# Expert phase of the feed-forward: the group loop on ScalarE, VectorE and TensorE split into named stages, with a hand-written order for the first groups

A Trainium2 kernel in raw Bass, reviewed for correctness before it was run.

## The reference

~~~python
import numpy as np
import jax
import jax.numpy as jnp
def _softmax(x, axis=-1):
    return jax.nn.softmax(x, axis=axis)
def _gelu(x):
    return jax.nn.gelu(x, approximate=True)
def _silu(x):
    return jax.nn.silu(x)
def _sigmoid(x):
    return jax.nn.sigmoid(x)
def _layernorm(x, axis=-1, eps=1e-05):
    m = jnp.mean(x, axis=axis, keepdims=True)
    v = jnp.var(x, axis=axis, keepdims=True)
    return (x - m) / jnp.sqrt(v + eps)
def _scatter_add(tgt, idx, src, axis=0):
    return tgt.at[idx].add(src)
def _segment_sum(src, seg, n):
    return jax.ops.segment_sum(src, seg, n)
kernel_name = 'mk_xattn_ffn_d1_seqx_r8_2a81ad'
def setup_inputs(seed: int=0):
    np.random.seed(seed)
    _w = jnp.asarray
    def _rec_inputs():
        import jax
        import jax.numpy as jnp
        _rk = jax.random.key(seed)
        x = -0.0003929 + 0.9999 * jax.random.normal(jax.random.fold_in(_rk, 1), (128, 64, 128), jnp.float32)
        _lenS = 64 - jax.random.randint(jax.random.fold_in(_rk, 7), (128,), 0, max(1, 64 // 4) + 1, jnp.int32)
        _lenS2 = 64 - jax.random.randint(jax.random.fold_in(_rk, 8), (128,), 0, max(1, 64 // 4) + 1, jnp.int32)
        _ctx_1024P = jax.random.normal(jax.random.fold_in(_rk, 11), (128, 16, 128), jnp.float32)
        _ctx_1024c = jax.random.dirichlet(jax.random.fold_in(_rk, 511), 0.3 * jnp.ones((16,), jnp.float32), (128, 64))
        _ctx_1024t = jnp.einsum('bsk,bkd->bsd', _ctx_1024c, _ctx_1024P)
        _ctx_1024t = _ctx_1024t * jax.lax.rsqrt(jnp.mean(jnp.square(_ctx_1024t)) + 1e-12) * 0.953939
        ctx_1024 = 2.81802e-05 + 1.00001 * (_ctx_1024t + 0.3 * jax.random.normal(jax.random.fold_in(_rk, 611), (128, 64, 128), jnp.float32))
        return (x, ctx_1024)
    x, ctx_1024 = _rec_inputs()
    def _L0_xattn_setup():
        import jax, jax.numpy as jnp
        import numpy as np
        NUM_HEADS = 16
        EPS = 1e-12
        def _l2_normalize(x):
            n = jnp.sqrt(jnp.sum(x * x, axis=-1, keepdims=True))
            return x / jnp.maximum(n, EPS)
        key = jax.random.key(seed)
        ks = jax.random.split(key, 9)
        B, L, S, D = (4, 512, 512, 128)
        s = 1.0 / np.sqrt(D)
        return {'q': jax.random.normal(ks[0], (B, L, D), jnp.float32), 'k': jax.random.normal(ks[1], (B, S, D), jnp.float32), 'v': jax.random.normal(ks[2], (B, S, D), jnp.float32), 'Wq': jax.random.normal(ks[3], (D, D), jnp.float32) * s, 'bq': jax.random.normal(ks[4], (D,), jnp.float32) * 0.01, 'Wk': jax.random.normal(ks[5], (D, D), jnp.float32) * s, 'bk': jax.random.normal(ks[6], (D,), jnp.float32) * 0.01, 'Wv': jax.random.normal(ks[7], (D, D), jnp.float32) * s, 'bv': jax.random.normal(ks[8], (D,), jnp.float32) * 0.01}
    _L0_xattn_all = _L0_xattn_setup()
    _L0_xattn_in = {k: v for k, v in _L0_xattn_all.items() if k in ('Wq', 'bq', 'Wk', 'bk', 'Wv', 'bv')}
    del _L0_xattn_all
    def _L0_ffn_setup():
        import jax, jax.numpy as jnp
        import numpy as np
        import math
        B, S, H, I, E = (4, 256, 128, 512, 8)
        TOP_K = 2
        CAPACITY_FACTOR = 1.25
        key = jax.random.key(seed)
        k1, k2, k3, k4, k5 = jax.random.split(key, 5)
        x = jax.random.normal(k1, (B, S, H), dtype=jnp.float32)
        W_router = jax.random.normal(k2, (E, H), dtype=jnp.float32) * (1.0 / math.sqrt(H))
        b_router = jnp.zeros((E,), dtype=jnp.float32)
        experts_inter = jax.random.normal(k3, (E, H, I), dtype=jnp.float32) * 0.02
        experts_out = jax.random.normal(k4, (E, I, H), dtype=jnp.float32) * 0.02
        return {'x': x, 'W_router': W_router, 'b_router': b_router, 'experts_inter': experts_inter, 'experts_out': experts_out}
    _L0_ffn_all = _L0_ffn_setup()
    _L0_ffn_in = {k: v for k, v in _L0_ffn_all.items() if k in ('W_router', 'b_router', 'experts_inter', 'experts_out')}
    del _L0_ffn_all
    return {'x': x, 'ctx_1024': ctx_1024, 'L0_xattn_Wq': _L0_xattn_in['Wq'], 'L0_xattn_bq': _L0_xattn_in['bq'], 'L0_xattn_Wk': _L0_xattn_in['Wk'], 'L0_xattn_bk': _L0_xattn_in['bk'], 'L0_xattn_Wv': _L0_xattn_in['Wv'], 'L0_xattn_bv': _L0_xattn_in['bv'], 'L0_ffn_W_router': _L0_ffn_in['W_router'], 'L0_ffn_b_router': _L0_ffn_in['b_router'], 'L0_ffn_experts_inter': _L0_ffn_in['experts_inter'], 'L0_ffn_experts_out': _L0_ffn_in['experts_out']}
def reference(x, ctx_1024, L0_xattn_Wq, L0_xattn_bq, L0_xattn_Wk, L0_xattn_bk, L0_xattn_Wv, L0_xattn_bv, L0_ffn_W_router, L0_ffn_b_router, L0_ffn_experts_inter, L0_ffn_experts_out):
    import jax
    import jax.numpy as jnp
    def _L0_xattn_ref(q, k, v, Wq, bq, Wk, bk, Wv, bv):
        import jax, jax.numpy as jnp
        import numpy as np
        NUM_HEADS = 16
        EPS = 1e-12
        def _l2_normalize(x):
            n = jnp.sqrt(jnp.sum(x * x, axis=-1, keepdims=True))
            return x / jnp.maximum(n, EPS)
        B = q.shape[0]
        H = NUM_HEADS
        qp = q @ Wq.T + bq
        kp = k @ Wk.T + bk
        vp = v @ Wv.T + bv
        def split(x):
            Bx, T, D = x.shape
            return x.reshape(Bx, T, H, D // H).transpose(0, 2, 1, 3)
        qh = split(qp)
        kh = _l2_normalize(split(kp))
        vh = _l2_normalize(split(vp))
        kv = jnp.einsum('bhsi,bhsj->bhij', kh, vh)
        xh = jnp.einsum('bhli,bhij->bhlj', qh, kv)
        Bx, Hh, L, I = xh.shape
        return xh.transpose(0, 2, 1, 3).reshape(Bx, L, Hh * I)
    def _L0_ffn_ref(x, W_router, b_router, experts_inter, experts_out):
        import jax, jax.numpy as jnp
        import numpy as np
        import math
        B, S, H, I, E = (4, 256, 128, 512, 8)
        TOP_K = 2
        CAPACITY_FACTOR = 1.25
        b, s, h = x.shape
        e = experts_inter.shape[0]
        T = b * s
        capacity = math.ceil(T / e * CAPACITY_FACTOR)
        x_flat = x.reshape(T, h)
        logits = x_flat @ W_router.T + b_router
        weights_flat = jax.nn.softmax(logits, axis=-1)
        top_vals, top_idx = jax.lax.top_k(weights_flat, TOP_K)
        topk_flat = jnp.zeros_like(weights_flat).at[jnp.arange(T)[:, None], top_idx].set(top_vals)
        routing_mask = (topk_flat > 0).astype(jnp.int32)
        order = jnp.argsort(-routing_mask, axis=0, stable=True)
        sorted_mask = jnp.take_along_axis(routing_mask, order, axis=0)
        sorted_mask = sorted_mask[:capacity]
        sorted_idx = order[:capacity]
        used_tokens = (sorted_idx * sorted_mask).reshape(-1)
        mask_flat = sorted_mask.reshape(-1).astype(x.dtype)
        inputs_tokens = x_flat[used_tokens] * mask_flat[:, None]
        inputs_tokens = inputs_tokens.reshape(capacity, e, h)
        inputs_weights = jnp.take_along_axis(topk_flat, sorted_idx, axis=0)
        hmid = jnp.einsum('ceh,ehi->cei', inputs_tokens, experts_inter)
        hmid = jax.nn.relu(hmid)
        out = jnp.einsum('cei,eih->ceh', hmid, experts_out)
        out = out * inputs_weights[:, :, None]
        combined = jnp.zeros((T, h), dtype=x.dtype).at[used_tokens].add(out.reshape(-1, h))
        return combined.reshape(b, s, h)
    x = x + _L0_xattn_ref(_layernorm(x, axis=-1), ctx_1024, ctx_1024, L0_xattn_Wq, L0_xattn_bq, L0_xattn_Wk, L0_xattn_bk, L0_xattn_Wv, L0_xattn_bv)
    x = x + _L0_ffn_ref(_layernorm(x, axis=-1), L0_ffn_W_router, L0_ffn_b_router, L0_ffn_experts_inter, L0_ffn_experts_out)
    return x
_drawn_inputs = setup_inputs
def setup_inputs(seed=0):
    import zlib
    import numpy as np
    out = dict(_drawn_inputs(seed))
    spreads = {'L0_ffn_b_router': (0.0, 0.8)}
    factors = {'L0_xattn_bq': 5.568,
     'L0_xattn_bk': 3.337,
     'L0_xattn_bv': 3.334,
     'L0_ffn_W_router': 8.0,
     'L0_ffn_experts_inter': 8.0,
     'L0_ffn_experts_out': 8.0}
    for name, (base, spread) in spreads.items():
        noise = np.random.default_rng([zlib.crc32(name.encode()), seed]).standard_normal(out[name].shape)
        drawn = base * np.exp(spread * noise) if base else spread * noise
        out[name] = jnp.asarray(drawn.astype(out[name].dtype))
    for name, factor in factors.items():
        out[name] = (out[name] * factor).astype(out[name].dtype)
    return out
~~~

## The kernel before

This version passed the check below.

Parts that the change does not touch are left out, as marked.

~~~python
import concourse.bass as bass
from concourse import mybir
from contextlib import ExitStack
F32 = mybir.dt.float32
F32R = mybir.dt.float32r
BF16 = mybir.dt.bfloat16
I32 = mybir.dt.int32
U32 = mybir.dt.uint32
ALU = mybir.AluOpType
ACT = mybir.ActivationFunctionType
AX = mybir.AxisListType
P = 128
BATCHES, SEQ, D = 128, 64, 128
HEADS, HD = 16, 8
EXPERTS, INNER, TOP_K = 8, 512, 2
TOKENS = BATCHES * SEQ
CAPACITY = -(-TOKENS * 5 // (EXPERTS * 4))
TILES = TOKENS // P
G = 4
CHUNKS = TILES // G
TOK = G * P
SLOTS = EXPERTS * CAPACITY
SLOT_TILES = CAPACITY // P
ROW_GATE, ROW_TOKEN, ROW = D, D + EXPERTS, D + EXPERTS + 8
NO_SLOT = 16384.0
LN_EPS, L2_EPS = 1e-5, 1e-12
RING = 4
ROWS_RING = 8
PLACES_RING = 4
IT = INNER // P
DUO = 2 * G
DUOS = CHUNKS // 2
PAIR = 2
GROUPS = SLOT_TILES // PAIR
ALL_GROUPS = EXPERTS * GROUPS
PG = PAIR * P
STEPS = range(-1, CHUNKS + 4)
# ... lines 38 to 44 left out
class Local:
    def __init__(self, engine, sem):
        self.engine, self.sem, self.count, self.named = engine, sem, 0, {}
    def add(self, instruction, name=None):
        instruction.then_inc(self.sem, 1)
        self.count += 1
        self.named[name] = self.count
    def wait(self, name=None):
        self.engine.wait_ge(self.sem, self.named[name] if name else self.count)
def build(nc, x, ctx_t, wq_t, bq, wkv_t, bkv, wr_t, br, w_in, w_out, out, slots):
    with ExitStack() as stack:
        def sb(name, shape, dt=F32):
            return stack.enter_context(nc.sbuf_tensor(name, shape, dt))
        def sem(name):
            return stack.enter_context(nc.semaphore(name))
# ... lines 60 to 135 left out
        ps0, ps1, ps2, ps3 = [stack.enter_context(nc.psum_tensor(f"ps{i}", [P, 1024], F32)) for i in range(4)]
# ... lines 137 to 143 left out
        ps_count = ps3[:, 912:912 + EXPERTS]
        def turned(t):
            e, g = t // GROUPS, t % GROUPS
            u = e * (GROUPS + 1) + g + (g >= 2)
# ... lines 148 to 190 left out
        def _(sp):
# ... lines 192 to 204 left out
            def load_weights(e):
                par = e % 2
                sp.dma_start(wi_sb[:, par, :], w_in[e]).then_inc(weights_loaded[par], 16)
                sp.dma_start(wo_sb[:, par, :].rearrange("p (t h) -> p t h", t=IT),
                             w_out[e].rearrange("(t p) h -> p t h", p=P)).then_inc(weights_loaded[par], 16)
            def load_slots(e):
                par = e % 2
                sp.dma_start(xg[:, par, 0:PAIR, :], slots_e[e][:, 0:PAIR, :]).then_inc(xg_begun[par], 16)
                sp.dma_start(xg[:, par, PAIR:SLOT_TILES, :], slots_e[e][:, PAIR:SLOT_TILES, :]) \
                    .then_inc(xg_loaded[par], 16)
            sp.dma_start(bkv_sb[:, :], bkv.rearrange("(a d) -> a d", a=1).broadcast_to([P, 2 * D])) \
                .then_inc(kv_consts_loaded, 16)
# ... lines 217 to 232 left out
            load_slots(0)
            sp.wait_ge(xg_loaded[0], 16)
            load_slots(1)
            for e in range(2, EXPERTS):
                sp.wait_ge(weights_low, 2 * (e - 2) + 2)
                load_weights(e)
                after(sp, group_turned, (e - 2) * GROUPS + GROUPS - 1)
# ... lines 240 to 242 left out
        def _(pool):
# ... lines 244 to 251 left out
            pool.memset(eps_sb[:, :], LN_EPS)
            order.wait()
            order.add(pool.affine_select(out=ident[:, :], in_=ident[:, :], compare_op=ALU.not_equal, fill=1.0,
                                         base=0, pattern=[[-1, P]], channel_multiplier=1))
            pool.affine_select(out=centre[:, :], in_=centre[:, :], compare_op=ALU.not_equal, fill=1.0 - 1.0 / D,
                               base=0, pattern=[[-1, P]], channel_multiplier=1)
            order.add(pool.affine_select(out=head_mask[:, :], in_=head_mask[:, :], compare_op=ALU.is_ge, fill=0.0,
                                         base=0, pattern=[[-HD, HEADS], [0, HD]], channel_multiplier=1))
            order.wait()
            pool.affine_select(out=head_mask[:, :], in_=head_mask[:, :], compare_op=ALU.is_ge, fill=0.0,
                               base=HD - 1, pattern=[[HD, HEADS], [0, HD]], channel_multiplier=-1)
            pool.affine_select(out=before[:, :], in_=before[:, :], compare_op=ALU.is_gt, fill=0.0,
                               base=0, pattern=[[1, P]], channel_multiplier=-1)
            pool.iota(iota8[:, :], pattern=[[1, EXPERTS]], base=0, channel_multiplier=0,
                      allow_small_or_imprecise_dtypes=True)
            pool.iota(slot_base[:, :], pattern=[[CAPACITY, EXPERTS]], base=-int(NO_SLOT), channel_multiplier=0,
                      allow_small_or_imprecise_dtypes=True)
            pool.iota(slot_no[:, :], pattern=[[P, SLOT_TILES]], base=0, channel_multiplier=1,
                      allow_small_or_imprecise_dtypes=True)
            pool.iota(token_no[:, :], pattern=[[P, TILES]], base=0, channel_multiplier=1)
            order.add(pool.iota(token[:, :, :], pattern=[[0, EXPERTS], [0, SLOT_TILES]], base=TOKENS,
                                channel_multiplier=1))
            order.wait()
            pool.drain().then_inc(consts_made, 2)
            def scatter(duo):
                for j in range(DUO * TOP_K):
                    c = 2 * duo + j // (G * TOP_K)
                    pool.indirect_dma_start(
                        slots[:, :], bass.IndirectOffsetOnAxis(ap=place_no[:, duo % PLACES_RING, j:j + 1], axis=0),
                        rows[:, c % ROWS_RING, j // TOP_K % G, :], None, bounds_check=SLOTS - 1, oob_is_err=False,
                    ).then_inc(rows_sent[duo], 16)
            for duo in range(DUOS):
# ... lines 284 to 286 left out
                elif duo < DUOS - 1:
                    after(pool, place_ready, duo)
                    least = pool.value_load(fewest[0:1, duo:duo + 1])
                    with pool.If(least < CAPACITY):
                        scatter(duo)
                        pool.wait_ge(rows_sent[duo], 16 * DUO * TOP_K)
                else:
                    for d in range(DUOS):
                        if not may_be_full(d):
# ... lines 296 to 308 left out
            for e in range(EXPERTS):
                after(pool, gates_made, e)
                if e > 0:
                    pool.wait_ge(rows_added[(e - 1) % 2], 16 * SLOT_TILES * ((e - 1) // 2 + 1))
                for j in range(SLOT_TILES):
                    if j % PAIR == 0:
                        after(pool, y_made, e * GROUPS + j // PAIR)
                    pool.indirect_dma_start(
                        out[:, :], bass.IndirectOffsetOnAxis(ap=token[:, e, j:j + 1], axis=0),
                        y_sb[:, e % 2, j, :], None, compute_op=ALU.add,
                    ).then_inc(rows_added[e % 2], 16)
            for b in range(2):
                pool.wait_ge(rows_added[b], 16 * SLOT_TILES * (EXPERTS // 2))
        @block.scalar
        def _(act):
# ... lines 324 to 331 left out
            def norm1(n):
                after(act, scales_ready, n)
                after(act, x_turned, n - 2)
                for g in range(G):
                    ins = act.activation(xn[:, n % 2, g, :], x_sb[:, n % RING, g, :], ACT.Identity,
                                         scale=inv[:, (n - 1) % ROWS_RING, 0, g:g + 1], bias=shift[:, (n - 1) % 2, g:g + 1])
                ins.then_inc(x_normed, 1)
            def high_part(e, which):
                par = e % 2
                if which == 0:
                    after(act, wi_centred, e)
                    act.copy(wi_hi[:, par, :], centred(e)).then_inc(weights_high, 1)
                else:
                    act.wait_ge(weights_loaded[par], 32 * (e // 2 + 1))
                    act.copy(wo_hi[:, par, :], wo_sb[:, par, :]).then_inc(weights_high, 1)
            for s in STEPS:
                n, l = s + 1, s - 2
                routing = s % 2 == 0 and valid(s - 4)
                if s == 0:
                    act.wait_ge(small_loaded, 16 * 4)
                if s == CHUNKS + 1:
                    for which in range(2):
                        high_part(0, which)
                if valid(s):
                    after(act, kv_projected, s)
                    after(act, norms_ready, s - 1)
                    act.activation(sq[:, :, :, :], ps_kv, ACT.Square).then_inc(kv_squared, 1)
                roots(s)
                if valid(s):
                    after(act, x_turned, s)
                    after(act, q_projected, s - 1)
                    act.copy(xnt[:, :], ps_t).then_inc(xnt_made, 1)
                    after(act, state_summed, s - 2)
                    act.copy(kvb[:, s % 2, :, 1, :], ps_kv[:, :, 1, :]).then_inc(v_made, 1)
                    after(act, norms_ready, s)
                    act.activation(kv_norm[:, :, :, :], ss[:, :, :, :], ACT.Sqrt).then_inc(kv_rooted, 1)
                if routing:
                    after(act, shift_ready, (s - 4) // 2)
                    act.activation(expo[:, :, :], shifted[:, :, :], ACT.Exp).then_inc(exp_ready, 1)
                if valid(s):
                    after(act, q_projected, s)
                    after(act, attended, s - 2)
                    act.activation(qt[:, s % 2, :], ps_q, ACT.Identity, bias=bq_sb[:, :]).then_inc(qt_made, 1)
                if valid(l):
                    after(act, x1_turned, l)
                    after(act, logits_ready, l - 1)
                    act.copy(x1t[:, :], ps_t).then_inc(x1t_made, 1)
                if valid(n):
                    norm1(n)
                if routing and valid(l):
                    act.activation(unused[:, :], eps_sb[:, :], ACT.Sqrt)
            for i in range(-1, ALL_GROUPS + 2):
                t, y = i + 1, i - 2
                if 0 <= y:
                    after(act, down_done, y)
                    after(act, y_turned, y - 2)
                    act.copy(yt[:, y % 2, :], ps3[:, 512 * (y % 2):512 * (y % 2) + PG]).then_inc(yt_made, 1)
                if t < ALL_GROUPS:
                    after(act, group_turned, t)
                    after(act, up_done, t - 2)
                    act.copy(xgt_hi[:, t % 2, :], turned(t)).then_inc(xgt_high, 1)
                if 0 <= i < ALL_GROUPS:
                    after(act, up_done, i)
                    after(act, down_done, i - 2)
                    act.activation(hid_hi[:, i % 2, :], [ps0, ps1][i % 2][:, :], ACT.Relu).then_inc(hid_high, 1)
                if 0 <= y:
                    e = y // GROUPS
                    if y % GROUPS == 0:
                        after(act, gates_made, e)
                        if e >= 2:
                            act.wait_ge(rows_added[e % 2], 16 * SLOT_TILES * (e // 2))
                    after(act, y_turned, y)
                    for q in range(PAIR):
                        j = y % GROUPS * PAIR + q
                        ins = act.activation(y_sb[:, e % 2, j, :],
                                             ps3[:, 512 * (y % 2) + PG + P * q:512 * (y % 2) + PG + P * (q + 1)],
                                             ACT.Copy, scale=gate[:, e % 2, j:j + 1])
                    ins.then_inc(y_made, 1)
                if 0 <= i < ALL_GROUPS and i % GROUPS < 2 and i // GROUPS + 1 < EXPERTS:
                    high_part(i // GROUPS + 1, i % GROUPS)
        @block.vector
        def _(dve):
            order = Local(dve, dve_order)
            order.add(dve.memset(earlier[:, 0, :], 0.0))
            def spread(scalars):
                return scalars.broadcast_to([P, DUO, EXPERTS])
            def stats(n):
                dve.wait_ge(x_loaded[n % RING], 16 * (n // RING + 1))
                for g in range(G):
                    ins = dve.bn_stats(sums[:, (n - 1) % 2, 0, g, :], x_sb[:, n % RING, g, :])
                order.add(ins, "sums 1")
            def means(s):
                order.wait("sums 1" if valid(s + 1) else "sums 2")
                for ln in range(2)[norms_of(s)]:
                    for g in range(G):
                        ins = dve.bn_aggr(mean_var[:, s % 2, ln, g, :], sums[:, s % 2, ln, g, :])
                ins.then_inc(var_ready, 1)
            def invert(s):
                after(dve, std_ready, s + 1)
                order.add(dve.reciprocal(inv[:, s % ROWS_RING, norms_of(s), :], std[:, norms_of(s), :]), "inverse")
            def shift_means(s):
                order.wait("inverse")
                if valid(s + 1):
                    dve.scalar_tensor_tensor(shift[:, s % 2, :], mean_var[:, s % 2, 0, :, 0], -1.0,
                                             inv[:, s % ROWS_RING, 0, :], ALU.mult, ALU.mult).then_inc(scales_ready, 1)
                else:
                    dve.sem_inc(scales_ready, 1)
            def sum_squares(s):
# ... lines 440 to 442 left out
            def guard_norms(s):
                order.wait("squares")
                dve.tensor_scalar(ss[:, :, :, :], ss[:, :, :, :], L2_EPS * L2_EPS, None, ALU.max).then_inc(norms_ready, 1)
            def mask_state(a):
                after(dve, state_summed, a)
# ... lines 448 to 455 left out
            def invert_norms(s):
                order.wait("norms")
                order.add(dve.reciprocal(key_scale[:, :, :], key_scale[:, :, :]), "key scale")
            def scale_keys(s):
                after(dve, state_summed, s - 2)
                after(dve, v_made, s)
                order.wait("key scale")
                dve.tensor_tensor(kvb[:, s % 2, :, 0, :].rearrange("p g (h i) -> p g h i", i=HD),
                                  ps_kv[:, :, 0, :].rearrange("p g (h i) -> p g h i", i=HD),
# ... lines 465 to 482 left out
            def even_step(s):
# ... lines 484 to 498 left out
                if routing:
                    order.wait("scaled")
                    dve.sem_inc(logits_taken, 1)
                    order.add(dve.tensor_tensor(logit[:, :, :], scaled[:, :, :], spread(br_sb[:, None, :]), ALU.add), "logits")
                if valid(n) or valid(l):
                    shift_means(s)
                if routing:
                    order.wait("logits")
                    for g in range(DUO):
                        ins = dve.max(best[:, g, :], logit[:, g, :])
                    order.add(ins, "best")
                if valid(s):
                    sum_squares(s)
                if routing:
                    order.wait("best")
                    dve.tensor_tensor(shifted[:, :, :], logit[:, :, :], spread(best[:, :, 0:1]),
                                      ALU.subtract).then_inc(shift_ready, 1)
                if valid(s):
                    guard_norms(s)
# ... lines 518 to 523 left out
                if routing:
                    order.wait("best numbers")
                    order.add(dve.tensor_tensor(
                        chosen[:, :, :, :], best_no[:, :, 0:TOP_K, None].broadcast_to([P, DUO, TOP_K, EXPERTS]),
# ... lines 528 to 530 left out
                if routing:
                    order.wait("chosen")
                    order.add(dve.tensor_tensor(either[:, :, :], chosen[:, :, 0, :], chosen[:, :, 1, :], ALU.add), "either")
                if valid(s):
# ... lines 535 to 543 left out
                if routing:
                    order.wait("total")
                    order.add(dve.reciprocal(total[:, :], total[:, :]), "inverse total")
            def odd_step(s):
# ... lines 548 to 551 left out
                if routing:
                    order.wait("inverse total")
                    order.add(dve.tensor_tensor(prob[:, :, :], expo[:, :, :], spread(total[:, :, None]), ALU.mult), "prob")
                if valid(n) or valid(l):
                    means(s)
                if routing:
                    order.wait("prob")
                    order.add(dve.tensor_tensor(gates[:, :, :], prob[:, :, :], either[:, :, :], ALU.mult), "gates")
                if valid(n) or valid(l):
                    invert(s)
                if routing:
                    order.wait("gates")
                    dve.tensor_scalar(routed[:, :, :], gates[:, :, :], 0.0, None, ALU.is_gt).then_inc(routed_ready, 1)
                if valid(n) or valid(l):
                    shift_means(s)
                if routing:
                    k = first % ROWS_RING
                    dve.tensor_tensor(rows[:, k:k + 2, :, ROW_GATE:ROW_TOKEN], by_chunk(gates[:, :, :]), inverse2(first),
                                      ALU.mult)
                    after(dve, routed_ready, duo)
# ... lines 572 to 575 left out
                if routing:
                    order.wait("in chunk")
                    ins = dve.tensor_tensor(earlier[:, 1 - duo % 2, :], earlier[:, duo % 2, :], in_chunk[:, :], ALU.add)
                    if duo == DUOS - 1:
                        ins.then_inc(all_earlier, 1)
                    else:
                        order.add(ins, "earlier")
                    dve.tensor_copy(rows[:, k:k + 2, :, ROW_TOKEN].rearrange("p k g -> p (k g)").bitcast(I32),
                                    token_no[:, first * G:first * G + DUO])
                if valid(s):
# ... lines 586 to 588 left out
                if routing:
# ... lines 590 to 592 left out
                    order.add(dve.tensor_tensor(place[:, :, :], ps_rank, spread(slot_base[:, None, :]), ALU.add), "places")
                    if may_be_full(duo) and duo < DUOS - 1:
                        dve.tensor_reduce(fewest[0:1, duo:duo + 1], ps_rank[0:1, 0, :], AX.X, ALU.min)
                if valid(s):
                    norm_products(s)
                if routing:
                    order.wait("places")
                    order.add(dve.tensor_tensor(place[:, :, :], place[:, :, :], fits[:, :, :], ALU.mult), "fitting places")
                if valid(s):
                    invert_norms(s)
                if routing:
                    order.wait("fitting places")
                    dve.sem_inc(rank_taken, 1)
                    order.add(dve.tensor_tensor(
# ... lines 607 to 610 left out
                if routing:
                    order.wait("places by choice")
                    order.add(dve.tensor_reduce(place_f[:, :, :], place_k[:, :, :, :], AX.X, ALU.add), "slots")
                if valid(a):
                    residual(a)
                if routing:
                    order.wait("slots")
                    if duo >= PLACES_RING:
                        dve.wait_ge(rows_sent[duo - PLACES_RING], 16 * DUO * TOP_K)
# ... lines 620 to 623 left out
            def split_biases():
# ... lines 625 to 627 left out
                for r in range(3):
                    order.add(dve.tensor_copy(bkv_part[:, r, :], left[:, :]))
                    order.wait()
                    if r == 0:
                        order.add(dve.tensor_scalar(bkv_rows[:, :], bkv_part[:, r, :], ident[:, r:r + 1], None, ALU.mult))
                    else:
                        order.add(dve.scalar_tensor_tensor(bkv_rows[:, :], bkv_part[:, r, :], ident[:, r:r + 1],
                                                           bkv_rows[:, :], ALU.mult, ALU.add))
                    if r < 2:
                        order.add(dve.tensor_tensor(bkv_rest[:, :], left[:, :], bkv_part[:, r, :], ALU.subtract))
                        order.wait()
                        left = bkv_rest
                order.wait()
                dve.sem_inc(bias_ready, 1)
            def low_part(e, which):
                par = e % 2
                after(dve, weights_high, 2 * e + which)
                if which == 0:
                    dve.tensor_tensor(wi_lo[:, par, :], centred(e), wi_hi[:, par, :].bitcast(F32),
                                      ALU.subtract).then_inc(weights_low, 1)
                else:
                    dve.tensor_tensor(wo_lo[:, par, :], wo_sb[:, par, :], wo_hi[:, par, :].bitcast(F32),
                                      ALU.subtract).then_inc(weights_low, 1)
            for s in STEPS:
                if s == -1:
                    split_biases()
                if s == 0:
                    dve.wait_ge(small_loaded, 16 * 4)
                    dve.wait_ge(wr_turned, 1)
                    dve.tensor_copy(wr_mid[:, :], ps_logit[:, 0, :]).then_inc(wr_ready, 1)
                if s % 2 == 0:
                    even_step(s)
                else:
                    odd_step(s)
                if s == CHUNKS + 1:
                    for which in range(2):
                        low_part(0, which)
            dve.wait_ge(all_summed, 1)
            order.add(dve.tensor_tensor(filled[:, :, :], slot_no[:, None, :].broadcast_to([P, EXPERTS, SLOT_TILES]),
                                        ps_count[:, :, None].broadcast_to([P, EXPERTS, SLOT_TILES]), ALU.is_lt), "filled")
            for i in range(-1, ALL_GROUPS):
                t = i + 1
                if t < ALL_GROUPS:
                    e, par = t // GROUPS, t // GROUPS % 2
                    after(dve, xgt_high, t)
                    dve.tensor_tensor(xgt_lo[:, t % 2, :], turned(t),
                                      xgt_hi[:, t % 2, :].bitcast(F32), ALU.subtract).then_inc(xgt_low, 1)
                    if t % GROUPS == 1:
                        dve.wait_ge(xg_loaded[par], 16 * (e // 2 + 1))
                        if e >= 2:
                            after(dve, y_made, (e - 2) * GROUPS + GROUPS - 1)
                        dve.tensor_copy(gate[:, par, :], xg[:, par, :, ROW_GATE + e])
                        if e == 0:
                            order.wait("filled")
                        dve.copy_predicated(token[:, e, :], filled[:, e, :],
                                            xg[:, par, :, ROW_TOKEN].bitcast(I32)).then_inc(gates_made, 1)
                if 0 <= i:
                    after(dve, hid_high, i)
                    after(dve, down_done, i - 2)
                    dve.scalar_tensor_tensor(hid_lo[:, i % 2, :], [ps0, ps1][i % 2][:, :], 0.0,
                                             hid_hi[:, i % 2, :].bitcast(F32), ALU.max,
                                             ALU.subtract).then_inc(hid_low, 1)
                    if i % GROUPS < 2 and i // GROUPS + 1 < EXPERTS:
                        low_part(i // GROUPS + 1, i % GROUPS)
        @block.tensor
        def _(pe):
            pe.wait_ge(consts_made, 2)
            def centre_wi(e):
                pe.wait_ge(weights_loaded[e % 2], 32 * (e // 2 + 1))
                pe.matmul(centred(e), centre[:, :], wi_sb[:, e % 2, :], start=True, stop=True).then_inc(wi_centred, 1)
            for s in STEPS:
                n, a, l = s + 1, s - 1, s - 2
                routing = s % 2 == 1 and valid(s - 5)
                duo = (s - 5) // 2
                if valid(a):
                    after(pe, kn_made, a)
                    after(pe, v_made, a)
                    after(pe, state_made, a - 1)
                    for g in range(G):
                        for h in range(2):
                            half = slice(SEQ * h, SEQ * (h + 1))
                            ins = pe.matmul(ps_state[:, h, g, :], kvb[half, a % 2, g, 0, :], kvb[half, a % 2, g, 1, :],
                                            start=True, stop=True)
                    ins.then_inc(state_summed, 1)
                if routing:
                    after(pe, routed_ready, duo)
                    pe.matmul(ps_rank, before[:, :], routed[:, :, :], start=True, stop=False)
                    for g in range(1, DUO):
                        pe.matmul(ps_rank[:, g:DUO, :], ones[:, :], routed[:, 0:DUO - g, :], start=False, stop=False)
                    pe.matmul(ps_rank, ones[:, :], earlier[:, duo % 2, None, :].broadcast_to([P, DUO, EXPERTS]),
                              start=False, stop=True).then_inc(rank_ready, 1)
                if s == 0:
                    pe.wait_ge(small_loaded, 16 * 4)
                    pe.matmul(ps_logit[:, 0, :], centre[:, :], wr_sb[:, :], start=True, stop=True).then_inc(wr_turned, 1)
                if valid(s):
                    after(pe, xnt_made, s)
                    after(pe, qt_made, s - 1)
                    pe.matmul(ps_q, wq_sb[:, :], xnt[:, :], start=True, stop=True).then_inc(q_projected, 1)
                if valid(l):
                    after(pe, x1_made, l)
                    after(pe, xnt_made, min(s, CHUNKS - 1))
                    after(pe, x1t_made, l - 1)
                    for g in range(G):
                        ins = pe.transpose(ps_t[:, P * g:P * (g + 1)], rows[:, l % ROWS_RING, g, 0:D], ident[:, :])
                    ins.then_inc(x1_turned, 1)
                if valid(a):
# ... lines 734 to 736 left out
                    for g in range(G):
                        for h in range(2):
                            tokens = slice(P * g + SEQ * h, P * g + SEQ * (h + 1))
                            ins = pe.matmul(ps_o[SEQ * h:SEQ * (h + 1), g, :], qt[:, a % 2, tokens], state[:, h, g, :],
                                            start=True, stop=True)
                    ins.then_inc(attended, 1)
                if s == -1:
                    pe.wait_ge(kv_consts_loaded, 16 * 2)
                    pe.wait_ge(bias_ready, 1)
                if valid(n):
# ... lines 747 to 749 left out
                    for g in range(G):
                        bank = ps0[:, 256 * g:256 * (g + 1)]
                        pe.matmul(bank, ct_sb[:, n % RING, P * g:P * (g + 1)], wkv_sb[:, :], start=True, stop=False)
                        ins = pe.matmul(bank, ones[:, :], bkv_rows[:, :], start=False, stop=True)
                    ins.then_inc(kv_projected, 1)
                if valid(l):
# ... lines 756 to 758 left out
                    if l >= 2:
                        after(pe, logits_taken, (l - 2) // 2)
                    if routing:
                        after(pe, rank_taken, duo)
                    for g in range(G):
                        ins = pe.matmul(ps_logit[:, l % 2 * G + g, :], x1t[:, P * g:P * (g + 1)], wr_mid[:, :],
                                        start=True, stop=True)
                    ins.then_inc(logits_ready, 1)
                if s == CHUNKS:
                    after(pe, kn_made, CHUNKS - 1)
                    after(pe, v_made, CHUNKS - 1)
                    centre_wi(0)
                if s == CHUNKS + 1:
                    after(pe, rank_taken, duo)
                    pe.matmul(ps_last, ones[:, :], earlier[:, 1 - duo % 2, :], start=True, stop=True).then_inc(last_summed, 1)
                if valid(n):
                    after(pe, x_normed, n)
                    if valid(l):
                        after(pe, x1t_made, l)
                    elif valid(s):
                        after(pe, xnt_made, s)
                    for g in range(G):
                        ins = pe.transpose(ps_t[:, P * g:P * (g + 1)], xn[:, n % 2, g, :], ident[:, :])
                    ins.then_inc(x_turned, 1)
            pe.wait_ge(all_earlier, 1)
            after(pe, rank_taken, DUOS - 1)
            pe.matmul(ps_count, ones[:, :], earlier[:, 1 - (DUOS - 1) % 2, :], start=True, stop=True).then_inc(all_summed, 1)
            for i in range(-1, ALL_GROUPS + 2):
                t, m, y = i + 1, i - 1, i - 2
                if t < ALL_GROUPS:
                    e, g = t // GROUPS, t % GROUPS
                    if g < 2:
                        pe.wait_ge((xg_begun, xg_loaded)[g][e % 2], 16 * (e // 2 + 1))
                    if g == 3 and e + 1 < EXPERTS:
                        after(pe, weights_low, 2 * (e + 1))
                    else:
                        after(pe, xgt_low, t - 1 if g == 2 else t - 2)
                    for q in range(PAIR):
                        ins = pe.transpose(turned(t)[:, P * q:P * (q + 1)],
                                           xg[:, e % 2, g * PAIR + q, 0:D], ident[:, :])
                    ins.then_inc(group_turned, 1)
                if 0 <= i < ALL_GROUPS:
                    e, par = i // GROUPS, i // GROUPS % 2
                    if i % GROUPS == 0:
                        after(pe, weights_low, 2 * e + 1)
                    after(pe, xgt_low, i)
                    after(pe, hid_low, i - 2)
                    for k in range(IT):
                        bank = [ps0, ps1][i % 2][:, PG * k:PG * (k + 1)]
                        w_hi, w_lo = (w[:, par, P * k:P * (k + 1)] for w in (wi_hi, wi_lo))
                        pe.matmul(bank, w_hi, xgt_hi[:, i % 2, :], start=True, stop=False)
                        pe.matmul(bank, w_hi, xgt_lo[:, i % 2, :], start=False, stop=False)
                        ins = pe.matmul(bank, w_lo, xgt_hi[:, i % 2, :], start=False, stop=True)
                    ins.then_inc(up_done, 1)
                    if i % GROUPS == 0 and e + 1 < EXPERTS:
                        centre_wi(e + 1)
                if 0 <= y:
                    after(pe, yt_made, y)
                    after(pe, y_made, y - 2)
                    for q in range(PAIR):
                        ins = pe.transpose(ps3[:, 512 * (y % 2) + PG + P * q:512 * (y % 2) + PG + P * (q + 1)],
                                           yt[:, y % 2, P * q:P * (q + 1)], ident[:, :])
                    ins.then_inc(y_turned, 1)
                if 0 <= m < ALL_GROUPS:
                    par = m // GROUPS % 2
                    after(pe, hid_low, m)
                    after(pe, y_made, m - 2)
                    bank = ps3[:, 512 * (m % 2):512 * (m % 2) + PG]
                    for k in range(IT):
                        h_hi, h_lo = (h[:, m % 2, PG * k:PG * (k + 1)] for h in (hid_hi, hid_lo))
                        w_hi, w_lo = (w[:, par, D * k:D * (k + 1)] for w in (wo_hi, wo_lo))
                        pe.matmul(bank, w_hi, h_hi, start=(k == 0), stop=False)
                        pe.matmul(bank, w_hi, h_lo, start=False, stop=False)
                        ins = pe.matmul(bank, w_lo, h_hi, start=False, stop=(k == IT - 1))
                    ins.then_inc(down_done, 1)
def kernel(x, ctx_1024, L0_xattn_Wq, L0_xattn_bq, L0_xattn_Wk, L0_xattn_bk, L0_xattn_Wv, L0_xattn_bv,
           L0_ffn_W_router, L0_ffn_b_router, L0_ffn_experts_inter, L0_ffn_experts_out):
    import numpy as np
    import concourse.bacc as bacc
    from concourse.bass_utils import run_bass_kernel_spmd
    nc = bacc.Bacc("TRN2", target_bir_lowering=False, num_devices=1)
    arrays = {
        "x": np.asarray(x).reshape(TOKENS, D),
        "ctx_t": np.asarray(ctx_1024).reshape(TOKENS, D).T,
        "wq_t": np.asarray(L0_xattn_Wq).T,
        "bq": np.asarray(L0_xattn_bq),
        "wkv_t": np.concatenate([np.asarray(L0_xattn_Wk).T, np.asarray(L0_xattn_Wv).T], axis=1),
        "bkv": np.concatenate([np.asarray(L0_xattn_bk), np.asarray(L0_xattn_bv)]),
        "wr_t": np.asarray(L0_ffn_W_router).T,
        "br": np.asarray(L0_ffn_b_router),
        "w_in": np.asarray(L0_ffn_experts_inter),
        "w_out": np.asarray(L0_ffn_experts_out),
    }
    arrays = {name: np.ascontiguousarray(a) for name, a in arrays.items()}
    drams = [nc.dram_tensor(name + "_dram", a.shape, F32, kind="ExternalInput").ap() for name, a in arrays.items()]
    out = nc.dram_tensor("out_dram", (TOKENS + P, D), F32, kind="ExternalOutput").ap()
    slots = nc.dram_tensor("slots_dram", (SLOTS, ROW), F32).ap()
    build(nc, *drams, out, slots)
    r = run_bass_kernel_spmd(nc, [{name + "_dram": a for name, a in arrays.items()}], core_ids=[0])
    return r.results[0]["out_dram"][0:TOKENS].reshape(BATCHES, SEQ, D)
~~~

## The change

The expert phase runs 40 groups of 256 slots through turn, split, up, relu, down, turn back and gate, with three engines in a software pipeline. The change names each stage as a small function and writes out the first two groups by hand. The first group can therefore run its up projection as soon as its own two slot tiles have arrived, while the rest of the expert's slots are still loading. Preparation of the second expert's weights moves behind the first group's output, and the regular loop takes over from group 2.

~~~diff
--- before.py
+++ after.py
@@ -379,36 +379,52 @@
                 if valid(n):
                     norm1(n)
                 if routing and valid(l):
                     act.activation(unused[:, :], eps_sb[:, :], ACT.Sqrt)
-            for i in range(-1, ALL_GROUPS + 2):
-                t, y = i + 1, i - 2
-                if 0 <= y:
-                    after(act, down_done, y)
-                    after(act, y_turned, y - 2)
-                    act.copy(yt[:, y % 2, :], ps3[:, 512 * (y % 2):512 * (y % 2) + PG]).then_inc(yt_made, 1)
-                if t < ALL_GROUPS:
-                    after(act, group_turned, t)
-                    after(act, up_done, t - 2)
-                    act.copy(xgt_hi[:, t % 2, :], turned(t)).then_inc(xgt_high, 1)
-                if 0 <= i < ALL_GROUPS:
-                    after(act, up_done, i)
-                    after(act, down_done, i - 2)
-                    act.activation(hid_hi[:, i % 2, :], [ps0, ps1][i % 2][:, :], ACT.Relu).then_inc(hid_high, 1)
-                if 0 <= y:
-                    e = y // GROUPS
-                    if y % GROUPS == 0:
-                        after(act, gates_made, e)
-                        if e >= 2:
-                            act.wait_ge(rows_added[e % 2], 16 * SLOT_TILES * (e // 2))
-                    after(act, y_turned, y)
-                    for q in range(PAIR):
-                        j = y % GROUPS * PAIR + q
-                        ins = act.activation(y_sb[:, e % 2, j, :],
-                                             ps3[:, 512 * (y % 2) + PG + P * q:512 * (y % 2) + PG + P * (q + 1)],
-                                             ACT.Copy, scale=gate[:, e % 2, j:j + 1])
-                    ins.then_inc(y_made, 1)
-                if 0 <= i < ALL_GROUPS and i % GROUPS < 2 and i // GROUPS + 1 < EXPERTS:
+            def out_rows(y):
+                after(act, down_done, y)
+                after(act, y_turned, y - 2)
+                act.copy(yt[:, y % 2, :], ps3[:, 512 * (y % 2):512 * (y % 2) + PG]).then_inc(yt_made, 1)
+            def high_rows(t):
+                after(act, group_turned, t)
+                after(act, up_done, t - 2)
+                act.copy(xgt_hi[:, t % 2, :], turned(t)).then_inc(xgt_high, 1)
+            def hidden(i):
+                after(act, up_done, i)
+                after(act, down_done, i - 2)
+                act.activation(hid_hi[:, i % 2, :], [ps0, ps1][i % 2][:, :], ACT.Relu).then_inc(hid_high, 1)
+            def gated(y):
+                e = y // GROUPS
+                if y % GROUPS == 0:
+                    after(act, gates_made, e)
+                    if e >= 2:
+                        act.wait_ge(rows_added[e % 2], 16 * SLOT_TILES * (e // 2))
+                after(act, y_turned, y)
+                for q in range(PAIR):
+                    j = y % GROUPS * PAIR + q
+                    ins = act.activation(y_sb[:, e % 2, j, :],
+                                         ps3[:, 512 * (y % 2) + PG + P * q:512 * (y % 2) + PG + P * (q + 1)],
+                                         ACT.Copy, scale=gate[:, e % 2, j:j + 1])
+                ins.then_inc(y_made, 1)
+            high_rows(0)
+            hidden(0)
+            high_rows(1)
+            hidden(1)
+            out_rows(0)
+            gated(0)
+            high_part(1, 0)
+            high_rows(2)
+            high_part(1, 1)
+            for i in range(2, ALL_GROUPS + 2):
+                if i > 2:
+                    out_rows(i - 2)
+                if i + 1 < ALL_GROUPS:
+                    high_rows(i + 1)
+                if i < ALL_GROUPS:
+                    hidden(i)
+                if i > 2:
+                    gated(i - 2)
+                if i < ALL_GROUPS and i % GROUPS < 2 and i // GROUPS + 1 < EXPERTS:
                     high_part(i // GROUPS + 1, i % GROUPS)
         @block.vector
         def _(dve):
             order = Local(dve, dve_order)
@@ -664,32 +680,44 @@
                         low_part(0, which)
             dve.wait_ge(all_summed, 1)
             order.add(dve.tensor_tensor(filled[:, :, :], slot_no[:, None, :].broadcast_to([P, EXPERTS, SLOT_TILES]),
                                         ps_count[:, :, None].broadcast_to([P, EXPERTS, SLOT_TILES]), ALU.is_lt), "filled")
-            for i in range(-1, ALL_GROUPS):
-                t = i + 1
-                if t < ALL_GROUPS:
-                    e, par = t // GROUPS, t // GROUPS % 2
-                    after(dve, xgt_high, t)
-                    dve.tensor_tensor(xgt_lo[:, t % 2, :], turned(t),
-                                      xgt_hi[:, t % 2, :].bitcast(F32), ALU.subtract).then_inc(xgt_low, 1)
-                    if t % GROUPS == 1:
-                        dve.wait_ge(xg_loaded[par], 16 * (e // 2 + 1))
-                        if e >= 2:
-                            after(dve, y_made, (e - 2) * GROUPS + GROUPS - 1)
-                        dve.tensor_copy(gate[:, par, :], xg[:, par, :, ROW_GATE + e])
-                        if e == 0:
-                            order.wait("filled")
-                        dve.copy_predicated(token[:, e, :], filled[:, e, :],
-                                            xg[:, par, :, ROW_TOKEN].bitcast(I32)).then_inc(gates_made, 1)
-                if 0 <= i:
-                    after(dve, hid_high, i)
-                    after(dve, down_done, i - 2)
-                    dve.scalar_tensor_tensor(hid_lo[:, i % 2, :], [ps0, ps1][i % 2][:, :], 0.0,
-                                             hid_hi[:, i % 2, :].bitcast(F32), ALU.max,
-                                             ALU.subtract).then_inc(hid_low, 1)
-                    if i % GROUPS < 2 and i // GROUPS + 1 < EXPERTS:
-                        low_part(i // GROUPS + 1, i % GROUPS)
+            def low_rows(t):
+                after(dve, xgt_high, t)
+                dve.tensor_tensor(xgt_lo[:, t % 2, :], turned(t), xgt_hi[:, t % 2, :].bitcast(F32),
+                                  ALU.subtract).then_inc(xgt_low, 1)
+            def gates_of(e):
+                par = e % 2
+                dve.wait_ge(xg_loaded[par], 16 * (e // 2 + 1))
+                if e >= 2:
+                    after(dve, y_made, (e - 2) * GROUPS + GROUPS - 1)
+                dve.tensor_copy(gate[:, par, :], xg[:, par, :, ROW_GATE + e])
+                if e == 0:
+                    order.wait("filled")
+                dve.copy_predicated(token[:, e, :], filled[:, e, :],
+                                    xg[:, par, :, ROW_TOKEN].bitcast(I32)).then_inc(gates_made, 1)
+            def low_hidden(i):
+                after(dve, hid_high, i)
+                after(dve, down_done, i - 2)
+                dve.scalar_tensor_tensor(hid_lo[:, i % 2, :], [ps0, ps1][i % 2][:, :], 0.0,
+                                         hid_hi[:, i % 2, :].bitcast(F32), ALU.max,
+                                         ALU.subtract).then_inc(hid_low, 1)
+            low_rows(0)
+            low_hidden(0)
+            low_rows(1)
+            gates_of(0)
+            low_hidden(1)
+            low_part(1, 0)
+            low_part(1, 1)
+            low_rows(2)
+            for i in range(2, ALL_GROUPS):
+                if i + 1 < ALL_GROUPS:
+                    low_rows(i + 1)
+                    if (i + 1) % GROUPS == 1:
+                        gates_of((i + 1) // GROUPS)
+                low_hidden(i)
+                if i % GROUPS < 2 and i // GROUPS + 1 < EXPERTS:
+                    low_part(i // GROUPS + 1, i % GROUPS)
         @block.tensor
         def _(pe):
             pe.wait_ge(consts_made, 2)
             def centre_wi(e):
@@ -782,56 +810,72 @@
                     ins.then_inc(x_turned, 1)
             pe.wait_ge(all_earlier, 1)
             after(pe, rank_taken, DUOS - 1)
             pe.matmul(ps_count, ones[:, :], earlier[:, 1 - (DUOS - 1) % 2, :], start=True, stop=True).then_inc(all_summed, 1)
-            for i in range(-1, ALL_GROUPS + 2):
-                t, m, y = i + 1, i - 1, i - 2
-                if t < ALL_GROUPS:
-                    e, g = t // GROUPS, t % GROUPS
-                    if g < 2:
-                        pe.wait_ge((xg_begun, xg_loaded)[g][e % 2], 16 * (e // 2 + 1))
-                    if g == 3 and e + 1 < EXPERTS:
-                        after(pe, weights_low, 2 * (e + 1))
-                    else:
-                        after(pe, xgt_low, t - 1 if g == 2 else t - 2)
-                    for q in range(PAIR):
-                        ins = pe.transpose(turned(t)[:, P * q:P * (q + 1)],
-                                           xg[:, e % 2, g * PAIR + q, 0:D], ident[:, :])
-                    ins.then_inc(group_turned, 1)
-                if 0 <= i < ALL_GROUPS:
-                    e, par = i // GROUPS, i // GROUPS % 2
-                    if i % GROUPS == 0:
-                        after(pe, weights_low, 2 * e + 1)
-                    after(pe, xgt_low, i)
-                    after(pe, hid_low, i - 2)
-                    for k in range(IT):
-                        bank = [ps0, ps1][i % 2][:, PG * k:PG * (k + 1)]
-                        w_hi, w_lo = (w[:, par, P * k:P * (k + 1)] for w in (wi_hi, wi_lo))
-                        pe.matmul(bank, w_hi, xgt_hi[:, i % 2, :], start=True, stop=False)
-                        pe.matmul(bank, w_hi, xgt_lo[:, i % 2, :], start=False, stop=False)
-                        ins = pe.matmul(bank, w_lo, xgt_hi[:, i % 2, :], start=False, stop=True)
-                    ins.then_inc(up_done, 1)
-                    if i % GROUPS == 0 and e + 1 < EXPERTS:
-                        centre_wi(e + 1)
-                if 0 <= y:
-                    after(pe, yt_made, y)
-                    after(pe, y_made, y - 2)
-                    for q in range(PAIR):
-                        ins = pe.transpose(ps3[:, 512 * (y % 2) + PG + P * q:512 * (y % 2) + PG + P * (q + 1)],
-                                           yt[:, y % 2, P * q:P * (q + 1)], ident[:, :])
-                    ins.then_inc(y_turned, 1)
-                if 0 <= m < ALL_GROUPS:
-                    par = m // GROUPS % 2
-                    after(pe, hid_low, m)
-                    after(pe, y_made, m - 2)
-                    bank = ps3[:, 512 * (m % 2):512 * (m % 2) + PG]
-                    for k in range(IT):
-                        h_hi, h_lo = (h[:, m % 2, PG * k:PG * (k + 1)] for h in (hid_hi, hid_lo))
-                        w_hi, w_lo = (w[:, par, D * k:D * (k + 1)] for w in (wo_hi, wo_lo))
-                        pe.matmul(bank, w_hi, h_hi, start=(k == 0), stop=False)
-                        pe.matmul(bank, w_hi, h_lo, start=False, stop=False)
-                        ins = pe.matmul(bank, w_lo, h_hi, start=False, stop=(k == IT - 1))
-                    ins.then_inc(down_done, 1)
+            def turn_rows(t):
+                e, g = t // GROUPS, t % GROUPS
+                if g < 2:
+                    pe.wait_ge((xg_begun, xg_loaded)[g][e % 2], 16 * (e // 2 + 1))
+                if g == 3 and e + 1 < EXPERTS:
+                    after(pe, weights_low, 2 * (e + 1))
+                else:
+                    after(pe, xgt_low, t - 1 if g == 2 else t - 2)
+                for q in range(PAIR):
+                    ins = pe.transpose(turned(t)[:, P * q:P * (q + 1)],
+                                       xg[:, e % 2, g * PAIR + q, 0:D], ident[:, :])
+                ins.then_inc(group_turned, 1)
+            def up(i):
+                e, par = i // GROUPS, i // GROUPS % 2
+                if i % GROUPS == 0:
+                    after(pe, weights_low, 2 * e + 1)
+                after(pe, xgt_low, i)
+                after(pe, hid_low, i - 2)
+                for k in range(IT):
+                    bank = [ps0, ps1][i % 2][:, PG * k:PG * (k + 1)]
+                    w_hi, w_lo = (w[:, par, P * k:P * (k + 1)] for w in (wi_hi, wi_lo))
+                    pe.matmul(bank, w_hi, xgt_hi[:, i % 2, :], start=True, stop=False)
+                    pe.matmul(bank, w_hi, xgt_lo[:, i % 2, :], start=False, stop=False)
+                    ins = pe.matmul(bank, w_lo, xgt_hi[:, i % 2, :], start=False, stop=True)
+                ins.then_inc(up_done, 1)
+            def turn_back(y):
+                after(pe, yt_made, y)
+                after(pe, y_made, y - 2)
+                for q in range(PAIR):
+                    ins = pe.transpose(ps3[:, 512 * (y % 2) + PG + P * q:512 * (y % 2) + PG + P * (q + 1)],
+                                       yt[:, y % 2, P * q:P * (q + 1)], ident[:, :])
+                ins.then_inc(y_turned, 1)
+            def down(m):
+                par = m // GROUPS % 2
+                after(pe, hid_low, m)
+                after(pe, y_made, m - 2)
+                bank = ps3[:, 512 * (m % 2):512 * (m % 2) + PG]
+                for k in range(IT):
+                    h_hi, h_lo = (h[:, m % 2, PG * k:PG * (k + 1)] for h in (hid_hi, hid_lo))
+                    w_hi, w_lo = (w[:, par, D * k:D * (k + 1)] for w in (wo_hi, wo_lo))
+                    pe.matmul(bank, w_hi, h_hi, start=(k == 0), stop=False)
+                    pe.matmul(bank, w_hi, h_lo, start=False, stop=False)
+                    ins = pe.matmul(bank, w_lo, h_hi, start=False, stop=(k == IT - 1))
+                ins.then_inc(down_done, 1)
+            turn_rows(0)
+            up(0)
+            turn_rows(1)
+            up(1)
+            down(0)
+            turn_back(0)
+            centre_wi(1)
+            for i in range(2, ALL_GROUPS + 2):
+                if i == 2:
+                    turn_rows(2)
+                if i + 1 < ALL_GROUPS:
+                    turn_rows(i + 1)
+                if i < ALL_GROUPS:
+                    up(i)
+                    if i % GROUPS == 0 and i // GROUPS + 1 < EXPERTS:
+                        centre_wi(i // GROUPS + 1)
+                if i > 2:
+                    turn_back(i - 2)
+                if i - 1 < ALL_GROUPS:
+                    down(i - 1)
 def kernel(x, ctx_1024, L0_xattn_Wq, L0_xattn_bq, L0_xattn_Wk, L0_xattn_bk, L0_xattn_Wv, L0_xattn_bv,
            L0_ffn_W_router, L0_ffn_b_router, L0_ffn_experts_inter, L0_ffn_experts_out):
     import numpy as np
     import concourse.bacc as bacc
~~~

## The check

The check is the build for the chip, then a run in the instruction-level simulator with its race detector on. The run must end, and the outputs must be finite and agree with the reference within bounds. The ways it can end:

A. it passes
B. a data race: two accesses to the same memory (SBUF, PSUM or DRAM) that nothing orders, a PSUM bank conflict among them
C. a semaphore race: a wait that different increments can meet, or an increment or clear that is not ordered with a wait and can change what the wait sees
D. deadlock or hang: instructions wait on each other for ever, whether the build finds the cycle, the simulator stops, or the run times out
E. NaN or inf turns up in an output or on the way
F. wrong values: finite, but they differ from the reference by more than the check allows
G. a read of memory that was never written or still holds another tile's data, or an access out of bounds
H. the build refuses the kernel: no space, an operand or instruction that the hardware rules do not allow, or a check of the builder such as low-precision accumulation
I. the chip stops the program with an error

## The review, before the run

The stage bodies keep their waits and operands; only the program order of the opening groups changes. The risks are therefore a wait cycle, an ordering that the old sequence gave for free, or a stage run twice or not at all. Here `GROUPS` is 5 and `ALL_GROUPS` is 40.

**Coverage.**
- TensorE: turns 0, 1, 2, then 3..39. Ups 0..39. Downs 0, then 1..39 (the last at i=40). Turn-backs 0, then 1..39 (the last at i=41). `centre_wi` 1, then 2..7.
- ScalarE: `out_rows` and `gated` 0, then 1..39. `high_rows` 0..2, then 3..39. `hidden` 0..39. `high_part` (1,0), (1,1), then experts 2..7.
- VectorE: `low_rows` and `low_hidden` 0..39, `gates_of` 0..7, `low_part` 1..7.

Every semaphore gets the same increments in the same numbering.

**Wait cycle in the opening.**
- `up(0)` needs `weights_low` ≥ 2 (set in the routing phase) and `xgt_low` ≥ 1. `low_hidden(0)` gives `hid_low` 1.
- `turn_rows(1)` feeds `high_rows(1)`, `low_rows(1)`, `up(1)`, `hidden(1)`.
- `down(0)` needs `hid_low` ≥ 1. `out_rows(0)` then lets `turn_back(0)` go.
- `gated(0)` needs `gates_made` ≥ 1, from `gates_of(0)`, which VectorE runs before `low_hidden(1)`.
- `centre_wi(1)` gives `wi_centred` 2, so `high_part(1, 0)` gives `weights_high` 3 and `low_part(1, 0)` gives `weights_low` 3.
- `low_part(1, 1)` needs `weights_high` 4. ScalarE reaches that after `high_rows(2)`, which needs only `turn_rows(2)`; that needs `xgt_low` ≥ 2, already met.
- `turn_rows(3)` needs `weights_low` ≥ 3, which is met. `up(2)` needs `xgt_low` 3 and `hid_low` 1; `down(1)` needs `hid_low` 2.

There is no cycle. After i=2 all three engines have completed exactly the set that the old loop had completed, and from i=3 the order is identical.

**Transposed rows and centred weights.** The layout of `turned` and `centred` is partly hidden. `u = e * (GROUPS + 1) + g + (g >= 2)` and the waits fit two alternating banks, with centred(1) taking the place after groups 0 and 1.
- Bank A holds turned(0), centred(1), turned(3). `up(0)` waits for `xgt_low` of group 0 before `centre_wi(1)`, and `turn_rows(3)` waits for `low_part(1, 0)`.
- Bank B holds turned(1), turned(2), turned(4), guarded by `xgt_low` t-1 and then t-2. Issuing turns 2 and 3 back to back touches different banks.

**ps3.** `down(0)`, `out_rows(0)`, `turn_back(0)`, `gated(0)` are chained on bank 0, and `down(2)` waits for `y_made` ≥ 1. `ps_count` (columns 912..919, bank 1) is read for `filled` before any `hid_low`, and `down(1)` waits for `hid_low` 2.

**ps0 and ps1.** `up(i)` waits `hid_low` of i-2. For groups 0 and 1, `xgt_low` comes after all routing work on VectorE and ScalarE.

**Reused SBUF.** `xgt_hi` and `xgt_lo` are protected by `up_done` t-2, `hid_hi` and `hid_lo` by `down_done` i-2, `yt` by `y_turned` y-2. The parity-1 weights are first used here. `load_weights(3)` waits `weights_low` ≥ 4, after the last reader of expert 1's raw weights.

**Slots.** `up(0)` and `hidden(0)` can now run before `xg_loaded[0]`, but they use only tiles 0 and 1, covered by `xg_begun[0]`. Later tiles are read after `turn_rows(1)` or `gates_of(0)` waits for `xg_loaded[0]`. Refilling `xg` parity 0 requires `group_turned` 5. That turn waits for `xgt_low` 3, and `low_rows(2)` still follows `gates_of(0)`, so the gate reads are done.

**Numerics and build.** Operands, accumulation flags, tile shapes and dtypes are unchanged. No other matmul comes between the start and stop of an up or down group.

The least trusted place is the handover from expert 0 to expert 1: `centre_wi(1)`, turns 2 and 3, and the two low parts. The bank map there is inferred, and an SBUF alias in the omitted allocations cannot be excluded. The visible waits close it under the only map that fits the version before.

A 92%, B 3%, C 1%, D 2%, E 0.3%, F 0.7%, G 0.5%, H 0.4%, I 0.1%.

Forecast: A

## The result

The version passed the check. It also gave the right result on a Trainium2 chip.

## Which parts matter

Each of these was run through the same check:

- the change without its part at lines 383 to 410 (from `for i in range(-1, ALL_GROUPS + 2):`) of the kernel before: deadlocked ("DeadlockException: Deadlock detected! / simulate(): machine quiescent with 27 timeline(s) still parked — deadlock: /   core 0 I-1393: parked on SemWait { wait: SyncWait { sync_type: semaphore, id: 172, ant_name: Some("wi_centred"), wait_mode: sem_ge_imm, wait_value: Some(2), wait_reg: None }, receive_overhead_ns: 8 }")
- the change without its part at lines 668 to 691 (from `for i in range(-1, ALL_GROUPS):`) of the kernel before: passed the check
- the change without its part at lines 786 to 833 (from `for i in range(-1, ALL_GROUPS + 2):`) of the kernel before: deadlocked ("DeadlockException: Deadlock detected! / simulate(): machine quiescent with 16 timeline(s) still parked — deadlock: /   core 0 I-1398: parked on SemWait { wait: SyncWait { sync_type: semaphore, id: 185, ant_name: Some("y_turned"), wait_mode: sem_ge_imm, wait_value: Some(1), wait_reg: None }, receive_overhead_ns: 8 }")

## Why

The change reorders stages on three queues and leaves their waits alone. What must hold is that the new opening orders form no cycle and keep each reuse of memory ordered. `ALL_GROUPS` is 40 and `GROUPS` is 5.

**The opening as written.**
- TensorE runs `down(0)`, `turn_back(0)`, `centre_wi(1)`, then `turn_rows(2)` and `turn_rows(3)` in trip i=2.
- ScalarE runs `out_rows(0)`, `gated(0)`, `high_part(1, 0)`, `high_rows(2)`, `high_part(1, 1)`.
- `turn_back(0)` needs `out_rows(0)`, `gated(0)` needs `turn_back(0)`, and `high_part(1, 0)` needs `centre_wi(1)`.
- `low_part(1, 0)` follows `high_part(1, 0)`. It gives `weights_low` 3, which `turn_rows(3)` awaits through `after(pe, weights_low, 2 * (e + 1))`.

Every arrow points forward on both queues.

**ScalarE's old order with the other two new (deadlock).** In the old loop `high_part(1, 0)` ends trip i=0, and the yt copy of group 0 comes later, in trip i=2. On TensorE `turn_back(0)` stands before `centre_wi(1)`. ScalarE stops at `high_part(1, 0)`, waiting for `wi_centred` 2, which `centre_wi(1)` gives. TensorE stops at `turn_back(0)`, waiting for `yt_made` 1, whose copy is behind ScalarE's wait. The message names `wi_centred` with value 2.

**TensorE's old order with the other two new (deadlock).** In old trip i=2 the turn of group 3 comes before the turn-back of group 0. On ScalarE `gated(0)` comes before `high_part(1, 0)`. ScalarE stops at `gated(0)`, waiting for `y_turned` 1. TensorE stops at the turn of group 3, waiting for `weights_low` 3. That needs `low_part(1, 0)` on VectorE, which needs `high_part(1, 0)`, behind ScalarE's wait. The message names `y_turned` with value 1.

The ScalarE and TensorE rewrites therefore depend on each other. Leaving `centre_wi(1)` first on TensorE while ScalarE gates first, or the reverse, has to be checked against the other queue each time.

**VectorE's old order with the other two new (passed).** There `low_rows(1)` and `gates_of(0)` precede `low_hidden(0)`. `high_rows(1)` waits for `turn_rows(1)` and stands behind `hidden(0)`, and neither needs `hid_low`. `low_part(1, 0)` then stands ahead of `low_rows(2)` and `low_hidden(1)`, and no stage up to `high_part(1, 0)` on ScalarE or `centre_wi(1)` on TensorE needs either. The VectorE reordering is thus not needed for the check. It lets `low_hidden(0)` run without standing behind `dve.wait_ge(xg_loaded[par], 16 * (e // 2 + 1))`. No run shows a time.

**Memory reuse in the opening.**
- `up(0)` waits for `xgt_low` 1 before `centre_wi(1)` is issued, so both readers of group 0's transposed rows have finished.
- `turn_rows(2)` takes the `t - 1` branch and waits for `xgt_low` 2. `turn_rows(3)` waits for the low part of expert 1's centred weights. With `u = e * (GROUPS + 1) + g + (g >= 2)`, groups 0 to 4 get u = 0, 1, 3, 4, 5. The gap at 2 fits centred(1) in an alternating pair. In the new order `up(1)` already waits for `xgt_low` 2 ahead of `turn_rows(2)`, so here that wait adds nothing. Under the inferred map, shortening the wait of `turn_rows(3)` would let TensorE overwrite centred weights still being read (not run).
- `turn_rows(0)` waits for `xg_begun`, and `up(0)` touches only those two slot tiles.

**Rejoining.** After trip i=2 each engine has issued the same stages as the old loop after its trip i=2. From i=3 on the orders agree, and that loop had passed.

**Not settled.** The bodies of `turned` and `centred` are left out, so the two-bank map is an inference that fits the pass.

## On a chip

A simulator pass leaves open how the engines' relative timing falls out on silicon; the Trainium skill (Architecture — The Big Picture) says the engines run in parallel and meet only through semaphores. Here that is answered in part: the result states that this version also gave the right result on a Trainium2 chip. Nothing shown gives the number of chip runs or the time gained.

## The review in hindsight

The forecast of A was right. The deciding step was the trace of the opening wait by wait, from `centre_wi(1)` through `high_part(1, 0)` to `weights_low` 3 and `turn_rows(3)`, followed by the check that after i=2 "all three engines have completed exactly the set that the old loop had completed".

It put least trust in "the handover from expert 0 to expert 1: `centre_wi(1)`, turns 2 and 3, and the two low parts". Both deadlocked variants close their cycle in that stretch, so the area was well chosen. The reason given there was the inferred bank map and a possible alias; the runs show that the order of stages across queues was a risk there as well.

One gap is real but did not affect the result. The trace says "There is no cycle" without saying which order pairs make that true. It does not state that `turn_back(0)` must stand before `turn_rows(3)` on TensorE once ScalarE gates group 0 before `high_part(1, 0)`, nor that `out_rows(0)` must precede `high_part(1, 0)` once TensorE centres after turning back. It also does not separate the VectorE reordering, which the check does not need, from the other two.

## What to carry to other kernels

When stages are reordered on several in-order queues, check the orders as a set: here the new ScalarE order with the old TensorE order deadlocked, and so did the reverse. For each wait in the moved stretch, list what stands before the increment on its own queue, and follow that back until it ends in work that waits for nothing unfinished. Where a hand-written opening hands over to a regular loop, compare the set of stages each engine has issued at the seam with that of the version that passed.
